# A change to a kernel

A Trainium2 kernel in Tile for eight cores. Each change is traced through the code before it is run; then its result is given, and at the end why.

## The inputs

From the reference program:

~~~python
kernel_name = 'mk_metaformer_d2_conv_nhwc128_524ca1'
~~~

The reference program's inputs, by name, type and shape, before any split over the cores:

~~~text
x: bfloat16 [4, 64, 64, 128]
L0_conv_w_qkv: bfloat16 [128, 384]
L0_conv_w_out: bfloat16 [128, 128]
L0_conv_b_out: bfloat16 [128]
L0_ffn_W: bfloat16 [128, 128]
L0_ffn_V: bfloat16 [128, 128]
L0_ffn_gamma: bfloat16 [128]
L0_ffn_beta: bfloat16 [128]
L1_conv_in_proj_w: bfloat16 [512, 128]
L1_conv_conv_w: bfloat16 [256, 1, 3, 3]
L1_conv_conv_b: bfloat16 [256]
L1_conv_x_proj_w: bfloat16 [4, 40, 256]
L1_conv_dt_proj_w: bfloat16 [4, 256, 8]
L1_conv_dt_proj_b: bfloat16 [4, 256]
L1_conv_A_logs: bfloat16 [1024, 16]
L1_conv_Ds: bfloat16 [1024]
L1_conv_norm_g: bfloat16 [256]
L1_conv_norm_b: bfloat16 [256]
L1_conv_out_proj_w: bfloat16 [128, 256]
L1_ffn_gate_w: bfloat16 [64, 128]
L1_ffn_gate_b: bfloat16 [64]
L1_ffn_weight1: bfloat16 [64, 129, 512]
L1_ffn_weight2: bfloat16 [64, 513, 128]
~~~

## The kernel

This version passes the check below. Parts that the changes do not touch are left out, as marked.

~~~python
from concourse import mybir, bass
from concourse.libnrt import (
    TRN2_NUM_CORES_PER_NODE,
    PhysicalAddress,
    get_dma_mask_from_physical,
    logical_to_physical_core_id,
)
from concourse.masks import make_identity
DBG = False
F32 = mybir.dt.float32
BF = mybir.dt.bfloat16
ACT = mybir.ActivationFunctionType
ALU = mybir.AluOpType
AX = mybir.AxisListType
NODE = TRN2_NUM_CORES_PER_NODE
GROUPS = [list(range(8))]
L = 4096
H = 2048
NJ = 8
KROW = [0, 2, 1, 3]
SCORE_MAX = 60.0
GAIN_MAX = 1.1
def input_shard_spec():
    return {
        "x": (("core_a", "core_b"), None, None, None),
        "L1_ffn_weight1": (("core_a", "core_b", "hbm"), None, None),
        "L1_ffn_weight2": (("core_a", "core_b", "hbm"), None, None),
    }
def _phys(node_id_4):
    return [logical_to_physical_core_id(lg, node_id_4, trn_type="TRN2") for lg in range(NODE)]
def _engines(ps, pd, taken, count):
    free = get_dma_mask_from_physical(ps, pd) & ~taken
    mine = [e for e in range(16) if free >> e & 1][:count]
    assert len(mine) == count, (ps, pd, taken)
    return sum(1 << e for e in mine)
def exchange(tc, sends, outs, n_wait, stream=None):
    nc = tc.nc
    arms_alike = _phys(0) == _phys(1)
# ... lines 39 to 66 left out
def kernel(tc, ins, outs):
    nc = tc.nc
    V, S, G, T = nc.vector, nc.scalar, nc.gpsimd, nc.tensor
# ... lines 70 to 73 left out
    def dump(name, ap):
        if not DBG:
            return
        d = nc.dram_tensor("dbg_" + name, list(ap.shape), ap.dtype)
        nc.sync.dma_start(out=d[tuple(slice(None) for _ in ap.shape)], in_=ap)
    from contextlib import ExitStack
    es = ExitStack()
    with es:
# ... lines 82 to 84 left out
        def use_ln_exp(after):
            with tc.issue_after(after.ins):
                S.preload_act_table_set("natural_log_exp_and_others")
        identf = cst.tile([128, 128], F32, name="identf")
        make_identity(nc, identf[:])
        ident = cst.tile([128, 128], BF, name="ident")
        V.tensor_copy(ident[:], identf[:])
        jm = cst.tile([128, 128], BF, name="jm")
        V.memset(jm[:], 1.0 / 128)
        cen = cst.tile([128, 128], BF, name="cen")
        V.tensor_scalar(cen[:], identf[:], -1.0 / 128, None, ALU.add)
        jm2 = cst.tile([128, 128], BF, name="jm2")
        V.memset(jm2[:], 1.0 / 256)
        jn2 = cst.tile([128, 128], BF, name="jn2")
        V.memset(jn2[:], -1.0 / 256)
        cen2 = cst.tile([128, 128], BF, name="cen2")
        V.tensor_scalar(cen2[:], identf[:], -1.0 / 256, None, ALU.add)
        ones = cst.tile([128, 128], BF, name="ones")
        V.memset(ones[:], 1.0)
        onef = cst.tile([128, 1], F32, name="onef")
        V.memset(onef[:], 1.0)
        eps5 = cst.tile([128, 1], F32, name="eps5")
        V.memset(eps5[:], 1e-5)
        eps6 = cst.tile([128, 1], F32, name="eps6")
        V.memset(eps6[:], 1e-6)
        def load(name, shape, src, eng=None, dtype=BF):
            t = wts.tile(shape, dtype, name=name)
            (eng or nc.sync).dma_start(out=t[:], in_=src)
            return t
        big = es.enter_context(tc.sbuf_pool(name="big", bufs=1))
        yf2 = big.tile([128, 2, H], BF, name="yf2")
        yf = yf2[:]
        x2own = big.tile([128, H], BF, name="x2own")
        sz = [big.tile([128, H], BF, name=f"sz{b}") for b in range(2)]
        ysb = big.tile([128, 2, H], BF, name="ysb")
        es12 = es.enter_context(ExitStack())
        bx1 = es12.enter_context(tc.sbuf_pool(name="bx1", bufs=1))
        x1 = bx1.tile([128, 2, H], BF, name="x1")
        x1own = bx1.tile([128, H], BF, name="x1own")
        xT = bx1.tile([128, H], BF, name="xT")
        xtok = bx1.tile([128, 32, 128], BF, name="xtok")
# ... lines 126 to 130 left out
        hm2 = cst.tile([128, 2], F32, name="hm2")
        V.memset(hm2[:, 0:1], -30000.0)
        V.memset(hm2[:, 1:2], 0.0)
        hmask = cst.tile([128, 1], F32, name="hmask")
# ... lines 135 to 144 left out
        win_n = wts.tile([128, 4, 128], BF, name="win_n")
# ... lines 146 to 149 left out
        cw_b = wts.tile([128, 2, 9], BF, name="cw_b")
# ... lines 151 to 153 left out
        cb_b = wts.tile([128, 2], BF, name="cb_b")
# ... lines 155 to 157 left out
        wbc_n = wts.tile([128, 2, 128], BF, name="wbc_n")
        wr_n = wts.tile([32, 2, 128], BF, name="wr_n")
# ... lines 160 to 163 left out
        wdt_n = wts.tile([128, 4, 4, 8], BF, name="wdt_n")
        V.memset(wdt_n[:], 0.0)
        dtb_b = wts.tile([128, 4], BF, name="dtb_b")
        alog_b = wts.tile([128, 4, 16], BF, name="alog_b")
        ds_b = wts.tile([128, 4], BF, name="ds_b")
# ... lines 169 to 181 left out
        w1b_n = wts.tile([32, 128], BF, name="w1b_n")
        for e in range(8):
            nc.sync.dma_start(out=w1b_n[4 * e:4 * e + 4, :], in_=ins["L1_ffn_weight1"][e, 128, :].rearrange("(c p) -> c p", p=128))
        w1b = wts.tile([128, 32], F32, name="w1b")
        w2b_n = load("w2b_n", [8, 128], ins["L1_ffn_weight2"][:, 512, :])
        w2b = wts.tile([128, 8], F32, name="w2b")
        def tofp(name, src, shape):
            t = wts.tile(shape, F32, name=name)
            V.tensor_copy(t[:], src)
            return t
# ... lines 192 to 200 left out
        Am = wts.tile([128, 4, 16], F32, name="Am")
        dgc = wts.tile([128, 2, 9, 128], BF, name="dgc")
        for b in range(2):
            for t in range(9):
                G.tensor_scalar(dgc[:, b, t, :], ident[:], cwf[:, b, t:t + 1], None, ALU.mult)
        sel = wts.tile([64, 4, 128], BF, name="sel")
        G.memset(sel[:], 1.0)
# ... lines 208 to 210 left out
        WT = wts.tile([128, 128], BF, name="WT")
        VT = wts.tile([128, 128], BF, name="VT")
        winT = wts.tile([128, 4, 128], BF, name="winT")
        wbcT = wts.tile([128, 2, 128], BF, name="wbcT")
        wrT = wts.tile([128, 2, 32], BF, name="wrT")
        wdtT = wts.tile([32, 4, 128], BF, name="wdtT")
        woT = wts.tile([128, 2, 128], BF, name="woT")
        gwT = wts.tile([128, 64], BF, name="gwT")
        sD = wts.tile([128, 1], F32, name="sD")
        dgD = wts.tile([128, 128], BF, name="dgD")
        def ln_cm(pool, ps, src, dst, n, eps):
            for c0 in range(0, n, 512):
                w = min(512, n - c0)
                sl = slice(c0, c0 + w)
                pc = ps.tile([128, 512], F32, name="pc", tag="b")
                T.matmul(pc[:, :w], cen[:], src[:, sl], start=True, stop=True)
                sq = pool.tile([128, 512], BF, name="sq", bufs=2)
                S.activation(sq[:, :w], pc[:, :w], ACT.Square)
                pv = ps.tile([128, 512], F32, name="pv", tag="b")
                T.matmul(pv[:, :w], jm[:], sq[:, :w], start=True, stop=True)
                lnv = pool.tile([128, 512], F32, name="lnv", bufs=2)
# ... lines 232 to 234 left out
        with ExitStack() as st:
            p1 = st.enter_context(tc.sbuf_pool(name="p1", bufs=1))
            QT = p1.tile([128, H], BF, name="QT")
            KT = p1.tile([128, L], BF, name="KT")
            Vt = p1.tile([128, 32, 128], BF, name="Vt")
            xnt = p1.tile([128, 32, 128], BF, name="xnt")
            xn = p1.tile([128, L], BF, name="xn")
            ps = st.enter_context(tc.psum_pool(name="psA", bufs=1))
            pb = st.enter_context(tc.sbuf_pool(name="p1b", bufs=1))
            def slot():
                return ps.tile([128, 2, 512], F32, name="sp", bufs=3)
            mv = p1.tile([128, 32, 2], F32, name="mv")
            nr = p1.tile([128, 32, 2], F32, name="nr")
            gram = ps.tile([128, 512], F32, name="av")
            for g in range(4):
                gs = slice(8 * g, 8 * g + 8)
                for j in range(8 * g, 8 * g + 8):
                    bs6 = p1.tile([128, 6], F32, name="bs6", bufs=8)
# ... lines 253 to 268 left out
            gs_ = p1.tile([128, 128], BF, name="gs_")
            V.tensor_copy(gs_[:], gram[:, 0:128])
            gw = ps.tile([128, 512], F32, name="den")
            T.matmul(gw[:, 0:256], gs_[:], wqkv[:, 0:256], start=True, stop=True)
            gp = p1.tile([128, 256], BF, name="gp")
# ... lines 274 to 276 left out
            qn = p1.tile([128, 2], F32, name="qn")
            V.tensor_scalar(qn[:], gw[:, 256:258], 1e-24, None, ALU.max)
            S.activation(qn[:], qn[:], ACT.Ln)
            S.activation(qn[:], qn[:], ACT.Exp, scale=-0.5)
            ksc = p1.tile([128, 1], F32, name="ksc")
            V.tensor_scalar(ksc[:], qn[:, 0:1], qn[:, 1:2], 10.0, ALU.mult, ALU.mult)
            def make_q(c):
                sl = slice(512 * c, 512 * c + 512)
                pq = slot()
                T.matmul(pq[:, 0, :], wqkv[:, 0:128], xn[:, sl], start=True, stop=True)
                V.tensor_scalar(QT[:, sl], pq[:, 0, :], ksc[:], None, ALU.mult)
            def make_kv(c):
                sl = slice(512 * c, 512 * c + 512)
                pk = slot()
                T.matmul(pk[:, 0, :], wqkv[:, 128:256], xn[:, sl], start=True, stop=True)
                for j in range(4):
                    T.matmul(pk[:, 1, 128 * j:128 * j + 128], xn[:, 512 * c + 128 * j:512 * c + 128 * j + 128], wqkv[:, 256:384], start=True, stop=True)
                V.tensor_copy(KT[:, sl], pk[:, 0, :])
                V.tensor_copy(Vt[:, 4 * c:4 * c + 4, :], pk[:, 1, :].rearrange("p (a b) -> p a b", a=4))
# ... lines 296 to 298 left out
            def make_xT(i):
                pt = slot()
                for j in range(8):
                    T.matmul(pt[:, j // 4, 128 * (j % 4):128 * (j % 4) + 128], xtok[:, 8 * i + j, :], ident[:], start=True, stop=True)
                V.tensor_copy(xT[:, 1024 * i:1024 * i + 1024], pt[:].rearrange("p a b -> p (a b)"))
            def trs(lst):
                pt = slot()
                for i, (dst, src, np_, nf) in enumerate(lst):
                    T.matmul(pt[:nf, i // 4, 128 * (i % 4):128 * (i % 4) + np_], src, ident[:np_, :np_], start=True, stop=True)
                for i, (dst, src, np_, nf) in enumerate(lst):
                    V.tensor_copy(dst, pt[:nf, i // 4, 128 * (i % 4):128 * (i % 4) + np_])
# ... lines 310 to 319 left out
            def rest():
                S.activation(Am[:], alog_b[:], ACT.Exp)
                V.tensor_scalar(Am[:], Am[:], -1.0, None, ALU.mult)
                V.tensor_reduce(sD[:], ds_b[:], AX.X, ALU.add)
                V.tensor_scalar(dgD[:], ident[:], sD[:], None, ALU.mult)
            extra[(1, 20)] = rest
            flags = p1.tile([128, 2], F32, name="flags")
            flagi = wts.tile([1, 2], mybir.dt.int32, name="flagi")
            def guard():
                mx = p1.tile([128, 2], F32, name="mx")
                V.tensor_reduce(mx[:, 0:1], QT[:], AX.X, ALU.max, apply_absolute_value=True)
                V.tensor_reduce(mx[:, 1:2], KT[:], AX.X, ALU.max, apply_absolute_value=True)
                bd = p1.tile([128, 2], F32, name="bd")
# ... lines 333 to 336 left out
                bh = p1.tile([128, 2, 128], F32, name="bh")
                V.tensor_scalar(bh[:, 0, :], identf[:], bd[:, 0:1], None, ALU.mult)
                V.tensor_scalar(bh[:, 1, :], identf[:], bd[:, 1:2], None, ALU.mult)
                T.matmul(pt[0:1, 1, 0:256], onef[:, 0:1], bh[:].rearrange("p a b -> p (a b)"), start=True, stop=True)
                hsum = p1.tile([1, 8], F32, name="hsum")
                V.tensor_reduce(hsum[:, 0:4], pt[0:1, 1, 0:128].rearrange("p (h d) -> p h d", h=4), AX.X, ALU.add)
                V.tensor_reduce(hsum[:, 4:5], hsum[:, 0:4], AX.X, ALU.max)
                V.tensor_reduce(hsum[:, 5:6], pt[0:1, 1, 128:256], AX.X, ALU.max)
                V.tensor_scalar(hsum[:, 6:7], hsum[:, 4:5], SCORE_MAX, None, ALU.is_gt)
                V.tensor_scalar(hsum[:, 7:8], hsum[:, 5:6], GAIN_MAX, None, ALU.is_gt)
                V.tensor_copy(flagi[:], hsum[:, 6:8])
            extra[(2, 4)] = guard
            def attend(qsl, qt, score_bias, x):
                av = ps.tile([128, 512], F32, name="av")
                den = ps.tile([128, 512], F32, name="den")
                pend = []
                def flush(n_keep):
                    while len(pend) > n_keep:
                        kc, hp, pp, first, last = pend.pop(0)
                        for j in range(2):
                            h = 2 * hp + j
                            hs = slice(32 * h, 32 * h + 32)
                            h2 = (h + 2) % 4
                            T.matmul(av[hs, :], Vt[:, kc, hs], pp[:, j, :], start=first, stop=last, tile_position=(0, 32 * h))
                            T.matmul(den[32 * h2:32 * h2 + 32, :], ones[:, 0:32], pp[:, j, :], start=first, stop=last, tile_position=(0, 32 * h2))
                for kc in range(32):
                    ksl = slice(128 * kc, 128 * kc + 128)
                    x(kc)
                    sps = [slot(), slot()]
                    for h in range(4):
                        hs = slice(32 * h, 32 * h + 32)
                        T.matmul(sps[h // 2][:, h % 2, :], KT[hs, ksl], qt[hs, :], start=True, stop=score_bias is None)
                    if score_bias is not None:
                        for h in range(4):
                            hs = slice(32 * h, 32 * h + 32)
                            T.matmul(sps[h // 2][:, h % 2, :], ones[hs, :], score_bias[hs, :], start=False, stop=True)
                    flush(0)
                    for hp in range(2):
                        pp = pb.tile([128, 2, 512], BF, name="pp", bufs=5)
# ... lines 376 to 379 left out
                avs = pb.tile([128, 512], F32, name="avs", bufs=2)
                dns = pb.tile([128, 512], F32, name="dns", bufs=2)
# ... lines 382 to 385 left out
                o = pb.tile([128, 512], BF, name="o", bufs=2)
                V.tensor_tensor(o[:], avs[:], dns[:], ALU.mult)
                return o
            def project(qsl, o):
                sp = slot()
                T.matmul(sp[:, 0, :], wout[:], o[:], start=True, stop=True)
                V.scalar_tensor_tensor(x1own[:, qsl], sp[:, 0, :], bout[:], xT[:, qsl], ALU.add, ALU.add)
            with tc.manual_schedule(engines={mybir.EngineType.PE}):
                for qc in range(4):
                    qsl = slice(512 * qc, 512 * qc + 512)
                    o = attend(qsl, QT[:, qsl], None, lambda kc: extra.get((qc, kc), lambda: None)())
                    if qc < 3:
                        extra[(qc + 1, 3)] = lambda qsl=qsl, o=o: project(qsl, o)
# ... lines 399 to 401 left out
            with tc.If(bad_score == 1):
                Mneg = pb.tile([128, H], BF, name="Mneg")
                nmx = pb.tile([128, 128], BF, name="nmx")
                V.memset(nmx[:], 0.0)
                with tc.For_i(0, H, 128) as q0:
                    qb1 = pb.tile([128, 128], BF, name="qb1")
                    V.tensor_copy(qb1[:], QT[:, bass.ds(q0, 128)])
                    hm = pb.tile([128, 4, 8], F32, name="hm")
                    for h in range(4):
                        hs = slice(32 * h, 32 * h + 32)
                        for c in range(4):
                            sp = slot()
                            for j in range(2):
                                T.matmul(sp[:, j, :], qb1[hs, :], KT[hs, 1024 * c + 512 * j:1024 * c + 512 * j + 512], start=True, stop=True)
                            V.tensor_reduce(hm[:, h, 2 * c:2 * c + 2], sp[:], AX.X, ALU.max)
                    hx = pb.tile([128, 4], F32, name="hx")
                    V.tensor_reduce(hx[:], hm[:], AX.X, ALU.max)
                    V.tensor_scalar(nmx[:].rearrange("p (h d) -> p h d", d=32)[:, :, 0], hx[:], -1.0, None, ALU.mult)
                    sp = slot()
                    T.matmul(sp[:, 0, 0:128], nmx[:], ident[:], start=True, stop=True)
                    V.tensor_copy(Mneg[:, bass.ds(q0, 128)], sp[:, 0, 0:128])
                with tc.For_i(0, H, 512) as q0:
                    qb5 = pb.tile([128, 512], BF, name="qb5")
                    V.tensor_copy(qb5[:], QT[:, bass.ds(q0, 512)])
                    mb5 = pb.tile([128, 512], BF, name="mb5")
                    V.tensor_copy(mb5[:], Mneg[:, bass.ds(q0, 512)])
                    project(bass.ds(q0, 512), attend(bass.ds(q0, 512), qb5[:], mb5[:], lambda kc: None))
        def pair_ag(me):
            b, h = me - me % 2, me % 2
            return [(b + p, x1own[:], x1[:, h, :], 8) for p in range(2)]
# ... lines 432 to 434 left out
        NC = NJ + H
        with tc.sbuf_pool(name="p2", bufs=1) as p2:
            stat = p2.tile([128, 2], F32, name="stat")
            stats = p2.tile([128, 8, 2], F32, name="stats")
            wx = p2.tile([128, NC], BF, name="wx")
            wxn = p2.tile([128, NC], BF, name="wxn")
            hal = p2.tile([128, NJ], BF, name="hal")
            with tc.psum_pool(name="ps2", bufs=8) as ps, tc.sbuf_pool(name="p2a", bufs=1) as pa_:
                tn = pa_.tile([128, H], BF, name="tn")
                ln_cm(pa_, ps, x1own, tn, H, eps5)
                bst = pa_.tile([128, 4, 6], F32, name="bst")
                for c in range(4):
                    pw = ps.tile([128, 512], F32, name="pw", tag="b")
# ... lines 448 to 451 left out
                m2 = pa_.tile([128, 1], F32, name="m2")
                V.tensor_tensor(m2[:], stat[:, 0:1], stat[:, 0:1], ALU.mult)
                V.tensor_tensor(stat[:, 1:2], stat[:, 1:2], m2[:], ALU.add)
                th = pa_.tile([128, NJ], BF, name="th")
                ln_cm(pa_, ps, x1[:, 0, H - NJ:H], th, NJ, eps5)
                pw = ps.tile([128, 512], F32, name="pw", tag="b")
# ... lines 458 to 463 left out
            tot = p2.tile([128, 2], F32, name="tot")
            V.tensor_reduce(tot[:], stats[:].rearrange("p r f -> p f r"), AX.X, ALU.add)
            V.tensor_scalar(tot[:], tot[:], 0.125, None, ALU.mult)
            mm = p2.tile([128, 4], F32, name="mm")
            V.tensor_tensor(mm[:, 0:1], tot[:, 0:1], tot[:, 0:1], ALU.mult)
            V.tensor_tensor(mm[:, 1:2], tot[:, 1:2], mm[:, 0:1], ALU.subtract)
            V.tensor_scalar(mm[:, 1:2], mm[:, 1:2], 0.0, None, ALU.max)
            S.activation(mm[:, 1:2], mm[:, 1:2], ACT.Ln, bias=eps5[:])
            S.activation(mm[:, 1:2], mm[:, 1:2], ACT.Exp, scale=-0.5)
# ... lines 473 to 475 left out
            V.tensor_scalar(wxn[:], wx[:], mm[:, 2:3], mm[:, 3:4], ALU.mult, ALU.add)
            V.tensor_scalar(wxn[:, 0:NJ], wxn[:, 0:NJ], hmask[:], None, ALU.add)
            ya = p2.tile([128, NC + 2], BF, name="ya")
            yb = p2.tile([128, NC + 2], BF, name="yb")
# ... lines 480 to 482 left out
            with tc.psum_pool(name="psR", bufs=8) as ps:
                cuts = [(0, NJ + 512)] + [(NJ + 512 * c, NJ + 512 * c + 512) for c in range(1, 4)]
                for it in range(NJ):
                    src, dst = (ya, yb) if it % 2 == 0 else (yb, ya)
                    for lo, hi in [(0, NJ)] + [(NJ + 512 * c, NJ + 512 * c + 512) for c in range(4)]:
                        pr = ps.tile([128, 512], F32, name="pr")
# ... lines 489 to 493 left out
            with tc.If(bad_gain == 1):
                with tc.psum_pool(name="psF", bufs=4) as ps, tc.sbuf_pool(name="pF", bufs=1) as pf_:
                    tn = pf_.tile([128, L], BF, name="tn")
                    ln_cm(pf_, ps, x1f, tn, L, eps5)
                    wxf = pf_.tile([128, L], F32, name="wxf")
                    for c in range(8):
                        pw = ps.tile([128, 512], F32, name="pw", tag="b")
                        T.matmul(pw[:], WT[:], tn[:, 512 * c:512 * c + 512], start=True, stop=True)
                        V.tensor_scalar(wxf[:, 512 * c:512 * c + 512], pw[:], mm[:, 2:3], mm[:, 3:4], ALU.mult, ALU.add)
                    yfull = pf_.tile([128, L], BF, name="yfull")
                    ycol = pf_.tile([128, 1], BF, name="ycol")
                    V.memset(ycol[:], 0.0)
                    with tc.For_i(0, L, 32) as t0:
                        wc = pf_.tile([128, 32], F32, name="wc")
                        V.tensor_copy(wc[:], wxf[:, bass.ds(t0, 32)])
                        yc = pf_.tile([128, 32], BF, name="yc")
                        for j in range(32):
                            pr = ps.tile([128, 512], F32, name="pr", tag="b")
                            T.matmul(pr[:, 0:1], VT[:], ycol[:] if j == 0 else yc[:, j - 1:j], start=True, stop=True)
                            S.activation(yc[:, j:j + 1], pr[:, 0:1], ACT.Sigmoid, bias=wc[:, j:j + 1])
                        V.tensor_copy(ycol[:], yc[:, 31:32])
                        V.tensor_copy(yfull[:, bass.ds(t0, 32)], yc[:])
                    V.tensor_copy(yown[:, 1 + NJ:1 + NC], yfull[:, bass.ds(half * H, H)])
                    last = S.activation(ycol[:], ycol[:], ACT.Copy)
                    use_ln_exp(last)
            V.tensor_tensor(x2own[:], x1own[:], yown[:, 1 + NJ:1 + NC], ALU.add)
        es12.close()
        bcd = nc.dram_tensor("bcd", [128, 2, H], BF)
        HC = H // 2
        with ExitStack() as st:
            p3 = st.enter_context(tc.sbuf_pool(name="p3", bufs=1))
            dts = [p3.tile([128, 2, H], BF, name=f"dt{k}") for k in range(4)]
            xcd = [p3.tile([128, 2, H], BF, name=f"xcd{i}") for i in range(2)]
            cbp = p3.tile([64, H], BF, name="cbp")
            def seq(t, odd, c):
                if odd:
                    return t.rearrange("p a (w g) -> p g a w", g=32)[:, 4 * c:4 * c + 4, :, :]
                return t.rearrange("p a j -> p j a")[:, 256 * c:256 * c + 256, :]
            def tok(t, odd):
                if odd:
                    return t.rearrange("p (g a w) -> p g a w", g=4, a=2)
                return t.rearrange("p (j a) -> p j a", a=2)
            with tc.psum_pool(name="ps3", bufs=8) as ps, tc.sbuf_pool(name="p3a", bufs=1) as pa_:
                xn3own = pa_.tile([128, H], BF, name="xn3own")
                xn3t = pa_.tile([128, 2, H], BF, name="xn3t")
                ln_cm(pa_, ps, x2own, xn3own, H, eps6)
                def pair_xn(me):
                    b, h = me - me % 2, me % 2
                    return [(b + p, xn3own[:], xn3t[:, h, :], 8) for p in range(2)]
                exchange(tc, pair_xn, [xn3t[:]], 16)
                xn3 = xn3t[:].rearrange("p a b -> p (a b)")
                xc1 = pa_.tile([128, L], BF, name="xc1")
                pads = [pa_.tile([128, 66, 66], BF, name=f"pad{b}") for b in range(2)]
                for b in range(2):
                    for e in (0, 65):
                        G.memset(pads[b][:, e:e + 1, :], 0.0)
                        G.memset(pads[b][:, :, e:e + 1], 0.0)
                for b in (1, 0):
                    for c in range(8):
                        pi = ps.tile([128, 512], F32, name="pi", tag="b")
                        T.matmul(pi[:], winT[:, b, :], xn3[:, 512 * c:512 * c + 512], start=True, stop=True)
                        if c % 2:
                            V.tensor_copy(pads[b][:, 1 + 8 * c:9 + 8 * c, 1:65], pi[:].rearrange("p (a b) -> p a b", a=8))
                        else:
                            S.activation(pads[b][:, 1 + 8 * c:9 + 8 * c, 1:65], pi[:].rearrange("p (a b) -> p a b", a=8), ACT.Copy)
                for b in (1, 0):
                    for c in range(8):
                        pi = ps.tile([128, 512], F32, name="pcv", tag="b")
                        for t in range(9):
                            dy, dx = t // 3, t % 3
                            T.matmul(pi[:], dgc[:, b, t, :], pads[b][:, 8 * c + dy:8 * c + dy + 8, dx:dx + 64], start=t == 0, stop=t == 8)
                        if b:
                            S.activation(xc1[:, 512 * c:512 * c + 512], pi[:], ACT.Silu, bias=cbf[:, b:b + 1])
                        else:
                            for o in range(2):
                                S.activation(seq(xcd[o][:], o, c), tok(pi[:], o), ACT.Silu, bias=cbf[:, b:b + 1])
                BCs = pa_.tile([128, 2, H], BF, name="BCs")
                dr = pa_.tile([32, L], BF, name="dr")
                for c in range(8):
                    sl = slice(512 * c, 512 * c + 512)
                    xcv = seq(xcd[0][:], 0, c)
                    pi = ps.tile([128, 512], F32, name="pbc", tag="b")
                    T.matmul(pi[:], wbcT[:, 1, :], xc1[:, sl], start=True, stop=False)
                    T.matmul(pi[:], wbcT[:, 0, :], xcv, start=False, stop=True)
                    S.activation(seq(BCs[0:64], 0, c), tok(pi[0:64, :], 0), ACT.Copy)
                    V.tensor_copy(seq(BCs[64:128], 1, c), tok(pi[64:128, :], 1))
                    pd = ps.tile([128, 512], F32, name="pdr", tag="b")
                    T.matmul(pd[:32, :], wrT[:, 1, :], xc1[:, sl], start=True, stop=False)
                    T.matmul(pd[:32, :], wrT[:, 0, :], xcv, start=False, stop=True)
                    V.tensor_copy(dr[:, sl], pd[:32, :])
                nc.sync.dma_start(out=bcd[:, :, :], in_=BCs[:])
                csh = pa_.tile([64, 2, H], BF, name="csh")
                for k in range(4):
                    for i in range(2):
                        r0 = 32 * KROW[k] + 16 * i
                        nc.scalar.dma_start(out=csh[16 * k:16 * k + 16, i, :], in_=bcd[r0:r0 + 16, k // 2, :])
                V.tensor_tensor(cbp[:], csh[:, 0, :], csh[:, 1, :], ALU.mult)
                for b in range(2):
                    for c in range(4):
                        sl = slice(512 * c, 512 * c + 512)
                        pz = ps.tile([128, 512], F32, name="pz", tag="b")
                        T.matmul(pz[:], winT[:, 2 + b, :], xn3own[:, sl], start=True, stop=True)
                        S.activation(sz[b][:, sl], pz[:], ACT.Silu)
                for k in (0, 2, 1, 3):
                    for c in range(8):
                        sl = slice(512 * c, 512 * c + 512)
                        pd = ps.tile([128, 512], F32, name="pdt", tag="b")
                        T.matmul(pd[:], wdtT[:, k, :], dr[:, sl], start=True, stop=True)
                        last = S.activation(seq(dts[k][:], k % 2, c), tok(pd[:], k % 2), ACT.Softplus, bias=dtbf[:, k:k + 1])
                use_ln_exp(last)
            with tc.psum_pool(name="psY", bufs=1) as ps, tc.sbuf_pool(name="p3b", bufs=1) as pb:
                yflat = ysb[:].rearrange("p a b -> p (a b)")
                carr = pb.tile([128, 16], BF, name="carr")
                per_k, units = {}, []
                for k in (0, 2, 1, 3):
                    for i, hf in enumerate((0, 1) if k < 2 else (1, 0)):
                        for n in range(16):
                            units.append(dict(k=k, i=i, hf=hf, n=n, fwd=k < 2, fp=k // 2, sp=1 - k // 2, js=slice(HC * hf, HC * hf + HC)))
                def prepare(k):
                    dtu = pb.tile([128, 2, H], BF, name="dtu", bufs=2)
                    V.tensor_tensor(dtu[:], dts[k][:], xcd[k % 2][:], ALU.mult)
                    dS = pb.tile([128, H], BF, name="dS", bufs=1)
                    V.tensor_tensor(dS[:], dts[k][:, 0, :], dts[k][:, 1, :], ALU.add)
                    ek = pb.tile([128, H], BF, name="ek", bufs=1)
                    for c in range(2):
                        pe = ps.tile([128, HC], F32, name="pb", bufs=2)
                        for j in range(2):
                            cs = slice(HC * c + 512 * j, HC * c + 512 * j + 512)
                            T.matmul(pe[:, 512 * j:512 * j + 512], sel[:, k, :], cbp[:, cs], start=True, stop=True)
                        V.tensor_tensor(ek[:, HC * c:HC * c + HC], pe[:], dtu[:, k // 2, HC * c:HC * c + HC], ALU.mult)
                    per_k[k] = (dtu, dS, ek)
                def zero(u):
                    k, n, js, sp, fp = u["k"], u["n"], u["js"], u["sp"], u["fp"]
                    if k not in per_k:
                        prepare(k)
                    dtu, dS, ek = per_k[k]
                    r = 32 * KROW[k] + n
                    Bb = pb.tile([128, 2, HC], BF, name="Bb", bufs=3)
                    Cb = pb.tile([128, 2, HC], BF, name="Cb", bufs=4)
                    nc.sync.dma_start(out=Bb[:], in_=bcd[r:r + 1, :, js].to_broadcast([128, 2, HC]))
                    nc.sync.dma_start(out=Cb[:], in_=bcd[r + 16:r + 17, :, js].to_broadcast([128, 2, HC]))
                    ap = pb.tile([128, HC], F32, name="ap", bufs=3)
                    S.activation(ap[:], dS[:, js], ACT.Exp, scale=Am[:, k, n:n + 1])
                    a2 = pb.tile([128, 2, HC], BF, name="a2", bufs=4)
                    S.activation(a2[:], dts[k][:, :, js], ACT.Exp, scale=Am[:, k, n:n + 1])
                    u.update(Cb=Cb, Bb=Bb, ap=ap, a2=a2)
                def first(u, idx):
                    k, n, js, sp, fp = u["k"], u["n"], u["js"], u["sp"], u["fp"]
                    dtu, Bb, a2 = per_k[k][0], u["Bb"], u["a2"]
                    b2 = pb.tile([128, 2, HC], BF, name="b2", bufs=2)
                    V.tensor_tensor(b2[:], dtu[:, :, js], Bb[:], ALU.mult)
                    m1 = pb.tile([128, HC], BF, name="m1", bufs=2)
                    (G if idx % 5 == 2 else V).tensor_tensor(m1[:], a2[:, sp, :], b2[:, fp, :], ALU.mult)
                    pq = ps.tile([128, HC], F32, name="pb", bufs=2)
                    for src, st_, en in ((b2[:, sp, :], True, False), (m1[:], False, True)):
                        for j in range(2):
                            cs = slice(512 * j, 512 * j + 512)
                            T.matmul(pq[:, cs], ident[:], src[:, cs], start=st_, stop=en)
                    u["pq"] = pq
                def second(u):
                    n, sp, fp, fwd, i = u["n"], u["sp"], u["fp"], u["fwd"], u["i"]
                    gh = pb.tile([128, 2, HC + 4], BF, name="gh", bufs=2)
                    cc = 1 if fwd else HC + 2
                    if i == 0:
                        V.memset(gh[:, sp, cc:cc + 1], 0.0)
                    else:
                        V.tensor_copy(gh[:, sp, cc:cc + 1], carr[:, n:n + 1])
                    init = 0.0 if i == 0 else carr[:, n:n + 1]
                    hs = gh[:, sp, 2:HC + 2]
                    ap, pq = u["ap"], u["pq"]
                    if fwd:
                        V.tensor_tensor_scan(hs, ap[:], pq[:], init, ALU.mult, ALU.add)
                    else:
                        V.tensor_tensor_scan(hs[:, ::-1], ap[:, ::-1], pq[:, ::-1], init, ALU.mult, ALU.add)
                    if i == 0:
                        e = HC + 1 if fwd else 2
                        V.tensor_copy(carr[:, n:n + 1], gh[:, sp, e:e + 1])
                    p0 = 1 if fwd else 3
                    V.tensor_tensor(gh[:, fp, 2:HC + 2], u["a2"][:, fp, :], gh[:, sp, p0:p0 + HC], ALU.mult)
                    q2 = pb.tile([128, 2, HC], BF, name="q2", bufs=2)
                    G.tensor_tensor(q2[:], gh[:, :, 2:HC + 2], u["Cb"][:], ALU.mult)
                    u["q2"] = q2
                state = {}
                def third(u):
                    k, n, hf, js, fp, q2 = u["k"], u["n"], u["hf"], u["js"], u["fp"], u["q2"]
                    if k % 2:
                        yv = yflat.rearrange("p (g a w) -> p a w g", a=2, w=64)[:, :, 32 * hf:32 * hf + 32, :]
                    else:
                        yv = yflat.rearrange("p (j a) -> p a j", a=2)[:, :, js]
                    if n == 0:
                        yp = state["yp"] = ps.tile([128, 2, HC], F32, name="yp")
                        ek = per_k[k][2]
                        for a in range(2):
                            for j in range(2):
                                cs = slice(512 * j, 512 * j + 512)
                                lo = HC * hf + 512 * j
                                if k == 0:
                                    T.matmul(yp[:, a, cs], dgD[:], xcd[0][:, a, lo:lo + 512], start=True, stop=False)
                                elif k % 2:
                                    T.matmul(yp[:, a, cs], ident[:], yv[:, a, 16 * j:16 * j + 16, :], start=True, stop=False)
                                else:
                                    T.matmul(yp[:, a, cs], ident[:], yv[:, a, cs], start=True, stop=False)
                                if a == fp:
                                    T.matmul(yp[:, a, cs], ident[:], ek[:, lo:lo + 512], start=False, stop=False)
                    yp = state["yp"]
                    for a in range(2):
                        for j in range(2):
                            cs = slice(512 * j, 512 * j + 512)
                            T.matmul(yp[:, a, cs], ident[:], q2[:, a, cs], start=False, stop=n == 15)
                    if n == 15:
                        if k % 2:
                            S.activation(yv, yp[:].rearrange("p a (w g) -> p a w g", g=32), ACT.Copy)
                        else:
                            S.activation(yv, yp[:], ACT.Copy)
                E = mybir.EngineType
                with tc.manual_schedule(engines={E.PE, E.DVE, E.Pool, E.Activation}):
                    N = len(units)
                    for t in range(N + 3):
                        if t < N:
                            zero(units[t])
                        if 0 <= t - 1 < N:
                            first(units[t - 1], t - 1)
                        if 0 <= t - 2 < N:
                            second(units[t - 2])
                        if 0 <= t - 3 < N:
                            third(units[t - 3])
        dump("y", ysb[:])
        def pair_a2a(me):
            b, h = me - me % 2, me % 2
            return [(b + p, ysb[:, p, :], yf[:, h, :], 8) for p in range(2)]
        exchange(tc, pair_a2a, [yf], 16)
        with ExitStack() as st:
            p4 = st.enter_context(tc.sbuf_pool(name="p4", bufs=1))
            w1 = p4.tile([128, 8, 512], BF, name="w1")
            nc.sync.dma_start(out=w1[:], in_=ins["L1_ffn_weight1"][:, 0:128, :].rearrange("e d h -> d e h"))
            w2 = p4.tile([128, 8, 4, 128], BF, name="w2")
            for e in range(8):
                nc.sync.dma_start(out=w2[:, e], in_=ins["L1_ffn_weight2"][e, 0:512, :].rearrange("(c p) o -> p c o", p=128))
            x3 = p4.tile([128, H], BF, name="x3")
            tn4 = p4.tile([128, H], BF, name="tn4")
            lg = p4.tile([64, H], F32, name="lg")
            ostage = p4.tile([128, 16, 128], BF, name="ostage")
            with tc.psum_pool(name="ps4", bufs=8) as ps, tc.sbuf_pool(name="p4a", bufs=1) as pa_:
                for c in range(4):
                    sl = slice(512 * c, 512 * c + 512)
                    pcs, sqs = [], []
                    for b in range(2):
                        pc = ps.tile([128, 512], F32, name="pc", tag="b")
                        T.matmul(pc[:], cen2[:], yf[:, b, sl], start=True, stop=False)
                        T.matmul(pc[:], jn2[:], yf[:, 1 - b, sl], start=False, stop=True)
                        sq = pa_.tile([128, 512], BF, name="sq4", bufs=4)
                        S.activation(sq[:], pc[:], ACT.Square)
                        pcs.append(pc)
                        sqs.append(sq)
                    pv = ps.tile([128, 512], F32, name="pv", tag="b")
                    T.matmul(pv[:], jm2[:], sqs[0][:], start=True, stop=False)
                    T.matmul(pv[:], jm2[:], sqs[1][:], start=False, stop=True)
                    lnv = pa_.tile([128, 512], F32, name="lnv", bufs=2)
                    S.activation(lnv[:], pv[:], ACT.Ln, bias=eps5[:])
                    S.activation(lnv[:], lnv[:], ACT.Exp, scale=-0.5)
                    po = ps.tile([128, 512], F32, name="po", tag="b")
                    for b in range(2):
                        yn = pa_.tile([128, 512], BF, name="yn", bufs=2)
                        V.tensor_tensor(yn[:], pcs[b][:], lnv[:], ALU.mult)
                        V.tensor_scalar(yn[:], yn[:], ngf[:, b:b + 1], nbf[:, b:b + 1], ALU.mult, ALU.add)
                        V.tensor_tensor(yn[:], yn[:], sz[b][:, sl], ALU.mult)
                        T.matmul(po[:], woT[:, b, :], yn[:], start=b == 0, stop=b == 1)
                    V.tensor_tensor(x3[:, sl], po[:], x2own[:, sl], ALU.add)
                ln_cm(pa_, ps, x3, tn4, H, eps5)
                for c in range(4):
                    sl = slice(512 * c, 512 * c + 512)
                    pg = ps.tile([128, 512], F32, name="pg", tag="b")
                    T.matmul(pg[:64, :], gwT[:], tn4[:, sl], start=True, stop=True)
                    V.tensor_scalar(lg[:, sl], pg[:64, :], gbf[:], None, ALU.add)
            dump("x3", x3[:])
            st8 = p4.tile([64, 9], F32, name="st8")
            V.max(st8[:, 0:8], lg[:])
            nm = p4.tile([64, 1], F32, name="nm")
            V.tensor_scalar(nm[:], st8[:, 0:1], -1.0, None, ALU.mult)
            ex = p4.tile([64, H], F32, name="ex")
            S.activation(ex[:], lg[:], ACT.Exp, bias=nm[:], accum_out=st8[:, 8:9])
            sts = p4.tile([64, 2, 9], F32, name="sts")
            def pair_st(me):
                b, h = me - me % 2, me % 2
                return [(b + p, st8[:], sts[:, h, :], 4) for p in range(2)]
            exchange(tc, pair_st, [sts[:]], 8)
            gm = p4.tile([64, 16], F32, name="gm")
            V.tensor_copy(gm[:].rearrange("p (a b) -> p a b", a=2), sts[:, :, 0:8])
            g8 = p4.tile([64, 8], F32, name="g8")
            V.max(g8[:], gm[:])
            dm = p4.tile([64, 3], F32, name="dm")
            V.tensor_scalar(dm[:, 0:2], sts[:, :, 0], g8[:, 0:1], None, ALU.subtract)
            V.tensor_scalar(dm[:, 2:3], st8[:, 0:1], g8[:, 0:1], None, ALU.subtract)
            S.activation(dm[:], dm[:], ACT.Exp)
            t2 = p4.tile([64, 2], F32, name="t2")
            V.tensor_tensor(t2[:], dm[:, 0:2], sts[:, :, 8], ALU.mult)
            tt = p4.tile([64, 1], F32, name="tt")
            V.tensor_reduce(tt[:], t2[:], AX.X, ALU.add)
            V.reciprocal(tt[:], tt[:])
            V.tensor_tensor(tt[:], tt[:], dm[:, 2:3], ALU.mult)
            PT = p4.tile([64, H], BF, name="PT")
            V.tensor_scalar(lg[:], lg[:], g8[:, 7:8], tt[:], ALU.is_ge, ALU.mult)
            V.tensor_tensor(PT[:], lg[:], ex[:], ALU.mult)
            pooled = p4.tile([128, 64], BF, name="pooled")
            pin = p4.tile([128, 8, 8], BF, name="pin")
            with tc.psum_pool(name="ps5", bufs=1) as ps, tc.sbuf_pool(name="p5a", bufs=1) as pa_:
                pp = ps.tile([128, 64], F32, name="pp")
                for j in range(16):
                    js = slice(128 * j, 128 * j + 128)
                    pt = ps.tile([128, 192], F32, name="pt", bufs=3)
                    T.matmul(pt[:, 0:128], tn4[:, js], ident[:], start=True, stop=True)
                    T.matmul(pt[:, 128:192], PT[:, js], ident[:64, :64], start=True, stop=True)
                    tk = pa_.tile([128, 192], BF, name="tk", bufs=3)
                    if j % 2:
                        V.tensor_copy(tk[:], pt[:])
                    else:
                        S.activation(tk[:], pt[:], ACT.Copy)
                    T.matmul(pp[:], tk[:, 0:128], tk[:, 128:192], start=j == 0, stop=j == 15)
                V.tensor_copy(pooled[:], pp[:])
                with tc.collective(replica_groups=GROUPS, shared_outs=[pin[:]], sems=1) as cc:
                    (recv,) = cc.sems
                    inc = cc.remote_dma_broadcast_einops(pin[:], pooled[:].rearrange("p (s e) -> p s e", s=8), remote_sem=recv, rearrange="R p S e -> S p R e")
                    cc.wait_inc(recv, inc, acquire=[pin[:]])
                pl = p4.tile([128, 8, 4], BF, name="pl")
                pv_ = pin[:].rearrange("p (b h) e -> p h e b", h=2)
                V.tensor_tensor(pl[:], pv_[:, 0], pv_[:, 1], ALU.add)
                ph = ps.tile([128, 8, 4, 4], F32, name="ph")
                for e in range(8):
                    for c in range(4):
                        T.matmul(ph[:, e, c, :], w1[:, e, 128 * c:128 * c + 128], pl[:, e, :], start=True, stop=True)
                hb = p4.tile([128, 32, 4], F32, name="hb")
                V.tensor_tensor(hb[:], ph[:].rearrange("p e c b -> p (e c) b"), w1b[:].unsqueeze(2).to_broadcast([128, 32, 4]), ALU.add)
                hg = p4.tile([128, 8, 4, 4], BF, name="hg")
                S.activation(hg[:].rearrange("p e c b -> p (e c) b"), hb[:], ACT.Gelu)
                po = ps.tile([128, 8, 4], F32, name="po")
                for e in range(8):
                    for c in range(4):
                        T.matmul(po[:, e, :], w2[:, e, c, :], hg[:, e, c, :], start=c == 0, stop=c == 3)
                oS = p4.tile([128, 8, 8], BF, name="oS")
# ... lines 833 to 835 left out
                oR = p4.tile([128, 8, 8], BF, name="oR")
# ... lines 837 to 840 left out
                pe = ps.tile([64, 128], F32, name="pe")
                T.matmul(pe[:], oR[:].rearrange("p r e -> p (r e)"), ident[:], start=True, stop=True)
                oE = p4.tile([64, 128], BF, name="oE")
                V.tensor_copy(oE[:], pe[:])
            with tc.psum_pool(name="ps6", bufs=4) as ps:
                for g in range(4):
                    pf = ps.tile([128, 4, 128], F32, name="pf")
# ... lines 848 to 855 left out
            oall = p4.tile([128, 8, 16, 128], BF, name="oall")
            def gather(me):
                return [(0, ostage[:], oall[:, me, :, :], 4)]
# ... lines 859 to 865 left out
~~~

## The check

Each version is built for the chip and then run in the instruction-level simulator with its race detector on. The run must end, and the outputs must be finite and agree with the reference within bounds. A version can fail by a data race, a semaphore race, a deadlock, NaN or inf, wrong values, a read of memory that it has not written, or a refusal by the build. The simulator fills memory that was never written with NaN and refuses most reads of bytes that still belong to an earlier tile. Tile gives a tile its slot at its first write; tiles of one tag take their slots in the order in which the code first writes them, while other ready work may be reordered; a deadlock over slots is found when the kernel is built.

## Change 1, to the kernel above

~~~diff
--- before.py
+++ after.py
@@ -637,11 +637,14 @@
                     a2 = pb.tile([128, 2, HC], BF, name="a2", bufs=4)
                     S.activation(a2[:], dts[k][:, :, js], ACT.Exp, scale=Am[:, k, n:n + 1])
                     u.update(Cb=Cb, Bb=Bb, ap=ap, a2=a2)
-                def first(u, idx):
+                def first(u):
                     k, n, js, sp, fp = u["k"], u["n"], u["js"], u["sp"], u["fp"]
                     dtu, Bb, a2 = per_k[k][0], u["Bb"], u["a2"]
                     b2 = pb.tile([128, 2, HC], BF, name="b2", bufs=2)
                     V.tensor_tensor(b2[:], dtu[:, :, js], Bb[:], ALU.mult)
+                    u["b2"] = b2
+                def blend(u, idx):
+                    sp, fp, a2, b2 = u["sp"], u["fp"], u["a2"], u["b2"]
                     m1 = pb.tile([128, HC], BF, name="m1", bufs=2)
                     (G if idx % 5 == 2 else V).tensor_tensor(m1[:], a2[:, sp, :], b2[:, fp, :], ALU.mult)
                     pq = ps.tile([128, HC], F32, name="pb", bufs=2)
@@ -665,6 +668,9 @@
                         V.tensor_tensor_scan(hs, ap[:], pq[:], init, ALU.mult, ALU.add)
                     else:
                         V.tensor_tensor_scan(hs[:, ::-1], ap[:, ::-1], pq[:, ::-1], init, ALU.mult, ALU.add)
+                    u["gh"] = gh
+                def post(u):
+                    n, sp, fp, fwd, i, gh = u["n"], u["sp"], u["fp"], u["fwd"], u["i"], u["gh"]
                     if i == 0:
                         e = HC + 1 if fwd else 2
                         V.tensor_copy(carr[:, n:n + 1], gh[:, sp, e:e + 1])
@@ -708,13 +714,17 @@
                 E = mybir.EngineType
                 with tc.manual_schedule(engines={E.PE, E.DVE, E.Pool, E.Activation}):
                     N = len(units)
-                    for t in range(N + 3):
-                        if t < N:
-                            zero(units[t])
-                        if 0 <= t - 1 < N:
-                            first(units[t - 1], t - 1)
+                    for t in range(-1, N + 3):
+                        if t + 1 < N:
+                            zero(units[t + 1])
                         if 0 <= t - 2 < N:
                             second(units[t - 2])
+                        if 0 <= t < N:
+                            first(units[t])
+                        if 0 <= t - 2 < N:
+                            post(units[t - 2])
+                        if 0 <= t < N:
+                            blend(units[t], t)
                         if 0 <= t - 3 < N:
                             third(units[t - 3])
         dump("y", ysb[:])
~~~

### Trace

1. The hunks, in order.
 - `first(u, idx)` becomes `first(u)`. It allocates `b2` (tag b2, bufs=2, SBUF), writes it on DVE and stores `u["b2"]`.
 - A new `blend(u, idx)` takes the rest of the old `first`: `m1` (bufs=2), `pq` (PSUM tag "pb", bufs=2) and four matmuls.
 - `second` ends after the scan and stores `u["gh"]`. A new `post(u)` holds the carry copy into `carr`, the product into `gh[:, fp]`, and `q2` on Pool.
 - The loop becomes `range(-1, N + 3)`, in the order zero(t+1), second(t-2), first(t), post(t-2), blend(t), third(t-3). Formerly it was zero(t), first(t-1), second(t-2), third(t-3).

2. Names and trips. `blend` reads `u["sp"]`, `u["fp"]`, `u["a2"]` and `u["b2"]`; `zero` stores a2 through `u.update(Cb=Cb, Bb=Bb, ap=ap, a2=a2)` and `first` stores b2 earlier in the same trip. `post` uses n, sp, fp, fwd, i and gh, all set. `u["pq"] = pq` and `u["q2"] = q2` still run inside blend and post.
 N = 4·2·16 = 128. At t=-1 only zero(0) runs. At t=0 the trip is zero(1), first(0), blend(0). At t=2 it is zero(3), second(0), first(2), post(0), blend(2). At t=130 only third(127) runs. Every unit is served once, and no name lacks a writer.

3. SBUF tags written in `zero(t+1)`.
 - Bb has 3 slots. Bb(t+1) replaces Bb(t-2), read by first(t-2) two trips earlier.
 - Cb has 4. Cb(t+1) replaces Cb(t-3), read by post(t-3) at trip t-1.
 - a2 has 4. a2(t+1) replaces a2(t-3), last read by post(t-3) at trip t-1.
 - ap has 3. ap(t+1) replaces ap(t-2), read by the scan of second(t-2), which now stands after zero(t+1) in the same trip.

4. Does the ap inversion close a cycle? At t=2, ACT issues the write of ap(3) and must wait for `V.tensor_tensor_scan(hs, ap[:], pq[:], ...)` of unit 0. On DVE that scan is preceded by b2(1), possibly m1(1), and the memset of gh(0). The scan needs ap(0), pq(0) and gh(0). pq(0) comes from PE's blend(0), which needs b2(0), m1(0) and `ident`. None of these needs ACT's ap(3). ACT therefore stalls until the scan and then proceeds: a loss of overlap, but not a cycle on an ordinary trip.

5. The other tags.
 - b2(t) replaces b2(t-2), read by blend(t-2).
 - gh(t-2) replaces gh(t-4), read by q2 in post(t-4).
 - q2(t-2) replaces q2(t-4), read by third(t-4) at trip t-1.
 - m1(t) replaces m1(t-2), read by PE at trip t-2.
 All earlier in the code order.

6. The carry. `init = 0.0 if i == 0 else carr[:, n:n + 1]` for unit u with i=1 reads what post(u-16) wrote, 14 or more trips before. The copy formerly inside `second` now follows first(t) on DVE, still within trip t, so the value is the same. The later overwrite for the next k (by post(u+16)) also follows the reads.

7. PSUM tag "pb" in ordinary trips. `yp` is [128, 2, 1024] F32, 8 KiB or 4 banks. A "pb" tile is 1024 F32, 4 KiB or 2 banks, and two slots make 4 banks. The sum is 8 banks, the whole 16 KiB of a partition that the Trainium skill gives in its page on PSUM. `pe` of `prepare` and `pq` of `blend` are both named "pb" and must share these two slots, since nothing else would fit.
 In an ordinary trip blend(t) allocates pq(t) with pq(t-1) live, and pq(t-2) has been read by second(t-2) earlier in the trip. Two slots suffice.

8. What happens when `zero` also calls `prepare(k)`? `if k not in per_k: prepare(k)` fires at units 0, 32, 64 and 96. Unit 0 meets empty slots at t=-1. Unit 32 comes at t=31, through zero(32), the first call of that trip.
 By then blend(29) at t=29 and blend(30) at t=30 have filled pq(29) and pq(30). Their only readers are second(29), later in trip t=31, and second(30), in trip t=32. pq(28) was freed by second(28) at t=30, and blend(30) took its place. Both slots of "pb" are therefore held when prepare(2) starts.

9. Following the waits at t=31. In `prepare`, `T.matmul(pe[:, 512 * j:512 * j + 512], sel[:, k, :], cbp[:, cs], ...)` is the first write of a "pb" tile, so it waits for a slot. The earliest slot is freed by the scan of second(29) on DVE.
 DVE's order in the code is dtu(32), dS, then `V.tensor_tensor(ek[:, HC * c:HC * c + HC], pe[:], ...)` for c=0 and c=1, and only then the gh copy and scan of unit 29. The loop is inside `tc.manual_schedule(engines={E.PE, E.DVE, E.Pool, E.Activation})`, which holds DVE and PE to the written order.
 So ek waits for pe, pe waits for the slot of pq(29), and that slot waits for the scan, which stands behind ek on DVE. The cycle is closed.

10. Could it have been the same before? In the old order zero(32) ran at t=32 with first(31) still to come. The live tile was pq(30) alone, pq(29) having been read by second(29) at t=31. One slot was free. pe for c=0 took it, ek freed it, and pe for c=1 could reuse it, so no scan was needed. The change adds one live pq at this point, because blend now runs one trip earlier relative to the next zero while second still lags two trips behind blend.

11. Could another release break the cycle? The only other "pb" slot holds pq(30), whose reader second(30) is later still on DVE. Moving the scan ahead of ek would need DVE reordered, which the manual schedule excludes. dtu (bufs=2), dS (bufs=1, last read by zero(31) at t=30) and ek (bufs=1, last read by third(16) at t=19) do not alter the wait.

12. Weighing. The ap inversion of step 4 only stalls. The pb shortage of step 9 is met on every schedule that keeps DVE's written order, at the first change of k, and no value is compared before it. Tile would be expected to find this while assigning slots at build. The left-out parts of attend, exchange, guard and ln_cm play no part. The forecast is a deadlock over the two "pb" PSUM slots at t=31, between prepare(2)'s matmul and ek and the scan of unit 29.

Verdict before the run: it deadlocks (chance of passing: 4 in 100).

### Result

The version deadlocked.

~~~text
concourse.bass_interp.DeadlockException: Deadlock detected!
Tile pb_6863 (needed by I-6864, InstMatmult from kernel.py::622) is waiting for a slot of tag 'pb' (without tag= or offset=, a tile's tag is its name) of pool 'psY' (bufs=2); all of that tag's slots are held by pb_6822, pb_6849.
Tile Cb_6899 (needed by I-6901, InstDMACopy from kernel.py::634) is waiting for a slot of tag 'Cb' (without tag= or offset=, a tile's tag is its name) of pool 'p3b' (bufs=4); all of that tag's slots are held by Cb_6778, Cb_6805, Cb_6832, Cb_6872.
Tile Bb_6925 (needed by I-6927, InstDMACopy from kernel.py::633) is waiting for a slot of tag 'Bb' (without tag= or offset=, a tile's tag is its name) of pool 'p3b' (bufs=3); all of that tag's slots are held by Bb_6831, Bb_6871, Bb_6898.
Tile ap_6875 (needed by I-6876, InstActivation from kernel.py::636) is waiting for a slot of tag 'ap' (without tag= or offset=, a tile's tag is its name) of pool 'p3b' (bufs=3); all of that tag's slots are held by ap_6781, ap_6808, ap_6835.
If the tiles on a line above must be live at the same time, raise bufs= for their tag or give some of them another tag.
Core 0, ins I-6865, InstMatmult from kernel.py::622 deadlocked waiting for instruction I-6864, InstMatmult from kernel.py::622 to start in instruction I-6865
Core 0, ins I-6866, InstTensorTensor from kernel.py::623 deadlocked waiting for instruction I-6865, InstMatmult from kernel.py::622 to complete in instruction I-6866
Core 0, ins I-6866, InstTensorTensor from kernel.py::623 deadlocked waiting for instruction I-6864, InstMatmult from kernel.py::622 to complete in instruction I-6866
Core 0, ins I-6868, InstMatmult from kernel.py::622 deadlocked waiting for instruction I-6864, InstMatmult from kernel.py::622 to start in instruction I-6868
Core 0, ins I-6870, InstTensorTensor from kernel.py::623 deadlocked waiting for instruction I-68
~~~

## Trying a fix

Step 9 found this. The message confirms it: pb_6863, whose writer is prepare's matmul at line 622, waits while pb_6822 and pb_6849 hold both slots. The repair must put the scan of unit t-2 before prepare; exchanging the two calls does so and keeps the new stages.

~~~diff
--- before.py
+++ after.py
@@ -716,8 +716,8 @@
                     N = len(units)
                     for t in range(-1, N + 3):
+                        if 0 <= t - 2 < N:
+                            second(units[t - 2])
                         if t + 1 < N:
                             zero(units[t + 1])
-                        if 0 <= t - 2 < N:
-                            second(units[t - 2])
                         if 0 <= t < N:
                             first(units[t])
~~~

At t=31 the scan of unit 29 now releases one pb slot before prepare(2). Both pe tiles can pass through it, each freed by its ek product, and pq(31) follows while pq(30) stays live. The same holds at t=63 and t=95. ap(t+1) also finds its slot released. Buffer counts and space stay unchanged, and the carry order holds. A fault hidden behind the deadlock remains possible, but none shows in the printed stages. Chance of passing: 93 in 100.

The patched version passed the check.

The run confirms that the exchange cures the fault; the patched version was not run on a chip. "The repair must put the scan of unit t-2 before prepare" is too wide: only the `pe` matmuls and ek need the scan first. `dtu` and `dS`, which take no "pb" slot, could stay ahead of it; their lead over the scan is given up.

## Why change 1 failed

An instruction that waits, directly or through another engine, for a new tile of a tag must not stand, on an engine in fixed order, ahead of the read that releases the slot the tile needs. Here ek waits on DVE for `pe`, and the scan that releases the slot stands behind ek. This follows from the code, `bufs=2` with `tc.manual_schedule`, and the build's message agrees. Before the change second lagged first by one trip, so `prepare` met one live pq and one free slot.

On a chip. The build stops while the instructions are being ordered, so no program exists and nothing reaches a chip.

The trace in hindsight. Steps 8 and 9 decided it, and both hold.

Step 10 is false where it says "blend now runs one trip earlier relative to the next zero while second still lags two trips behind blend". zero leads first/blend by one trip both before (t against t-1) and after (t+1 against t). What changed is second: it lagged first by one trip and now lags blend by two. Its count of one live pq in the old order is right.

The ap inversion of step 4 is a wait for a scan that needs nothing from ACT's ap(t+1), so by the code it only stalls. The patched version writes the scan before zero and so removes the inversion; its pass does not test that reading.

To carry over. When a software pipeline gains a trip of lag between the writer and the reader of a tag, recount the live tiles of that tag at the rare calls that also allocate from it, such as a per-group prepare, and see whether the releasing read stands after them on an engine in fixed order.
